# A change to a kernel

A Trainium2 kernel in raw Bass. Each change is traced through the code before it is run; then its result is given, and at the end why.

## The inputs

The reference program's inputs, by name, type and shape:

~~~text
x: float32 [8, 512, 512]
ctx_768: float32 [8, 512, 384]
L0_attn_ln_gamma: float32 [512]
L0_attn_ln_beta: float32 [512]
L0_attn_w_qkv: float32 [512, 3072]
L0_attn_w_out: float32 [1024, 512]
L0_attn_log_temp: float32 [1]
L0_xattn_Wq: float32 [512, 512]
L0_xattn_bq: float32 [512]
L0_xattn_Wk: float32 [384, 512]
L0_xattn_bk: float32 [512]
L0_xattn_Wv: float32 [384, 512]
L0_xattn_bv: float32 [512]
L0_xattn_Wo: float32 [512, 512]
L0_xattn_bo: float32 [512]
L0_ffn_W_fc: float32 [2048, 512]
L0_ffn_b_fc: float32 [2048]
L0_ffn_A_fc: float32 [16, 512]
L0_ffn_B_fc: float32 [2048, 16]
L0_ffn_W_proj: float32 [512, 2048]
L0_ffn_b_proj: float32 [512]
L0_ffn_A_proj: float32 [16, 2048]
L0_ffn_B_proj: float32 [512, 16]
~~~

## The kernel

This version passes the check below. Parts that the changes do not touch are left out, as marked.

~~~python
from contextlib import ExitStack
import numpy as np
import concourse.bass as bass
from concourse import mybir
P = 128
F32, BF16, F16 = mybir.dt.float32, mybir.dt.bfloat16, mybir.dt.float16
I8, I32 = mybir.dt.int8, mybir.dt.int32
ALU = mybir.AluOpType
ACT = mybir.ActivationFunctionType
AX = mybir.AxisListType
ABSMAX = bass.bass_isa.ReduceOp.absmax
NB, T, D = 8, 512, 512
NT, KC = T // P, D // P
H, DH = 16, 64
INNER = H * DH
PAIRS = INNER // P
QKV_UNITS = 2 * PAIRS + 2 * NT
DC, CC = 384, 384 // P
XD = 32
G = P // XD
# ... lines 21 to 23 left out
LN_EPS = 1e-5
CLAMP = 10000.0
# ... lines 26 to 32 stand in the diff
START_AT = tuple((0, 2, 4)[n % 3] for n in range(2 * LEAD))
CLIP_SPAN = 64.0
# ... lines 35 to 39 left out
class Chain:
    def __init__(self, eng, sem, per, at, base=0):
        self.eng, self.sem, self.per, self.at, self.n, self.base = eng, sem, per, at, 0, base
    def step(self, ins):
        self.n += 1
        ins.then_inc(self.sem, 1)
    def wait(self):
        self.eng.wait_ge(self.sem, self.at * self.per + self.base + self.n)
    def link(self, ins):
        self.step(ins)
        self.wait()
    def end(self):
        assert self.n == self.per, (self.n, self.per)
def decoder(nc, x, ctx_768, g_ln, b_ln, w_qkv, w_out, log_temp, Wq, bq, Wk, bk, Wv, bv, Wo, bo,
            W_fc, b_fc, A_fc, B_fc, W_proj, b_proj, A_proj, B_proj, out):
    tok = lambda a: a.rearrange("(t p) d -> p t d", p=P)
    col = lambda a: a.rearrange("(k p) -> p k", p=P)
    chunk = lambda a: a.rearrange("(k p) n -> p k n", p=P)
# ... lines 58 to 63 left out
    x1_scr = scratch("x1_scr", (NB, P, NT, D), F32)
    half_scr = [scratch(f"half{n}_scr", (NB * KC, P, T), F16) for n in range(4)]
    v_scr = scratch("v_scr", (NB * KC, P, NT, P), F32)
# ... lines 67 to 69 left out
    x2_scr = scratch("x2_scr", (NB, P, NT, D), F32)
    with ExitStack() as ctx:
        def sb(name, shape, dt):
# ... lines 73 to 79 stand in the diff
            def __init__(self, at=0):
                self.at = at
            def __call__(self, dt, *dims):
                size = {F32: 4, I32: 4, BF16: 2, F16: 2, I8: 1}[dt]
                n = int(np.prod(dims))
                words = (n * size + 3) // 4
                a = arena[:, self.at:self.at + words]
                self.at += words
                assert self.at <= ARENA, self.at
                if dt != F32:
                    a = a.bitcast(dt)
                a = a[:, 0:n]
                if len(dims) == 2:
                    return a.rearrange("p (a b) -> p a b", a=dims[0])
                if len(dims) == 3:
                    return a.rearrange("p (a b c) -> p a b c", a=dims[0], b=dims[1])
                if len(dims) == 4:
                    return a.rearrange("p (a b c d) -> p a b c d", a=dims[0], b=dims[1], c=dims[2])
                return a
        ident = sb("ident", [P, P], F32)
        identb = sb("identb", [P, P], BF16)
        identh = sb("identh", [P, P], F16)
# ... lines 102 to 104 left out
        scale = sb("scale", [P, 12], F32)
# ... lines 106 to 113 left out
        C_QKV, C_DOTS, C_O, C_Y, NEG_SD, C_OFF, C_FC, C_PROJ, B_FCS, B_PROJS, C_HW = range(11)
# ... lines 115 to 117 left out
        bet = sb("bet", [P, KC], F32)
# ... lines 119 to 134 left out
        dve_step = sem("dve_step")
# ... lines 136 to 138 left out
        def S(name):
            if name not in names:
                names[name] = sem(name)
            return names[name]
# ... lines 143 to 169 left out
            "rs_tile": H * NT,
            **{f"dq_stored{s}": 16 for s in range(4)},
        }
        def hold(e):
            e.sem_inc(S(f"held_{e.engine.name}"), 1)
# ... lines 175 to 177 left out
        def batches(e, body):
            with e.Fori(0, NB // 2) as j:
                body(j * 2, 0)
                body(j * 2 + 1, 1)
        def batches_peeled(e, body):
            for b in (0, 1):
                body(b, b)
            with e.Fori(1, NB // 2 - 1) as j:
                body(j * 2, 0)
                body(j * 2 + 1, 1)
            for b in (NB - 2, NB - 1):
                body(b, b % 2)
        def through(e, body):
            body(0, 0)
            with e.Fori(0, NB // 2 - 1) as j:
# ... lines 193 to 195 left out
        def is_batch(b, n):
            return isinstance(b, int) and b == n
        def ahead(e, load, store):
            load(0, 0)
            with e.Fori(0, NB // 2 - 1) as j:
# ... lines 201 to 206 left out
        cB = Carve()
        xB = cB(F32, 2, NT, D)
        hB = cB(F32, 2, KC, T)
        wqkv_f = cB(F32, KC, 3 * INNER)
# ... lines 211 to 226 stand in the diff
        hqC = cC(BF16, 2, KC, T)
        cD = Carve()
        hqD = cD(BF16, 2, KC, T)
        q8D = cD(I8, 8, T)
        qkvD = cD(BF16, 2, QKV_UNITS, T)
        cE = Carve()
        qE = cE(BF16, PAIRS, T)
        kE = cE(BF16, PAIRS, T)
        dq8 = cE(I8, 4, NT, T)
        ymax = cE(F32, 4, NT)
        m8 = cE(I8, 4, NT)
        negm_b = cE(F32, 2, H * NT)
        sum_b = cE(F32, 2, H * NT)
        e_dump = cE(BF16, 2 * NT, T)
        cF = Carve(max(cD.at, cE.at))
        floor_row = cF(F32, T)
        sum_back = cF(F32, NB * H * NT)
        log_sum = cF(F32, NB * H * NT)
        cG = Carve()
# ... lines 246 to 250 left out
        negm_g = cG(F32, 2, H * NT)
        KEPT = NB * PAIRS - PAIRS // 2
# ... lines 253 to 258 stand in the diff
                return oG_last[:, m, :] if m < PAIRS // 2 else oG[:, n - PAIRS // 2, :]
            return oG[:, n, :] if isinstance(n, int) else oG[:, bass.ds(n, 1), :].rearrange("p a t -> p (a t)")
        PT = [bank[:, 2 * s:2 * s + 2, :].rearrange("p a b -> p (a b)").bitcast(BF16)
              .rearrange("p (j i) -> p j i", j=NT) for s in (0, 1)]
        cH = Carve(NT * INNER)
# ... lines 264 to 266 left out
        cI = Carve(cH.at)
        Wq_s = cI(F32, KC, D)
        bq16 = cI(F32, KC)
        x1_odd = cI(F32, NT, D)
        y8 = cI(I8, NT, D)
        assert cI.at <= cG.at - KEPT * T
        x1_of = [Carve(at)(F32, NT, D) for at in (NT * INNER // 2, 0, NT * INNER, NT * INNER + NT * D)]
        x1_of[1] = x1_odd
        assert NT * INNER + 2 * NT * D <= cH.at
        cQ = Carve(cG.at - KEPT * T + NB * NT * D)
        x1T = cQ(F32, 2, KC, T)
        q32 = cQ(F32, KC, T)
        q_halves = cQ(F16, 2, 2, KC, T)
        cX = Carve()
        X_END = ARENA - 42 * 256
# ... lines 282 to 332 left out
        assert cW.at <= ARENA - 42 * 256
        cK = Carve(ARENA - 42 * 256)
        Wo_s = cK(F32, KC, D)
        bo_s = cK(F32, D)
        oK = cK(F32, 2, KC, T)
        xK = cK(F32, 2, NT, D)
# ... lines 339 to 342 left out
        def _(sp):
            with nc.allow_non_contiguous_dma(reason="one column of 512 numbers"):
                sp.dma_start(gam[:, :], col(g_ln)).then_inc(const_in, 16)
                sp.dma_start(bet[:, :], col(b_ln)).then_inc(const_in, 16)
            sp.dma_start(ltemp[:, :], log_temp.rearrange("(a b) -> a b", a=1).broadcast_to([P, 1])
# ... lines 348 to 350 left out
            def load_x(b):
                sp.dma_start(xB[:, b % 2], tok(x[b])).then_inc(S(f"x_in{b % 2}"), 16)
# ... lines 353 to 366 stand in the diff
                    sp.wait_ge(S("h8_done"), b - 1)
                sp.dma_start(hC[:, b % 2], h_scr[b]).then_inc(S(f"h_in{b % 2}"), 16)
# ... lines 369 to 371 left out
            for b in range(NB):
# ... lines 373 to 379 stand in the diff
                if b == NB - 1:
                    sp.wait_ge(S("z_turned"), NB * NT)
# ... lines 382 to 394 stand in the diff
                rows = lambda w, r: w.rearrange("(p a) d -> p (a d)", p=P)[:, KC * D * r:KC * D * (r + 1)]
# ... lines 396 to 406 left out
            def at4(scr, b):
# ... lines 408 to 416 stand in the diff
            def store_qkv(b, par):
# ... lines 418 to 423 left out
            def load_pair(b, p):
                sp.wait_ge(S("rs_tile"), (b * H + 2 * p + 2) * NT)
                src = at4(qkv_scr, b)
                sp.dma_start(qE[:, p, :], src[:, p, :]).then_inc(S(f"sc_in{p}"), 16)
                sp.dma_start(kE[:, p, :], src[:, PAIRS + p, :]).then_inc(S(f"sc_in{p}"), 16)
            def store_dq(b, h):
# ... lines 430 to 444 stand in the diff
            def load_dq(b, h):
# ... lines 446 to 457 left out
            def heads_dma(b, par):
                more = not is_batch(b, NB - 1)
# ... lines 460 to 472 left out
            sp.dma_start(Wq_s, chunk(Wq)).then_inc(S("wI_in"), 16)
            with nc.allow_non_contiguous_dma(reason="a column of 512 numbers"):
                sp.dma_start(bq16, col(bq)).then_inc(S("wI_in"), 16)
# ... lines 476 to 480 left out
            for b in range(NB):
                sp.wait_ge(S("x1_ready"), b + 1)
                sp.dma_start(x1_scr[b], x1_of[b % 4]).then_inc(S("x1_stored"), 16)
                sp.wait_ge(S("split_done"), (NB + b) * KC + KC)
# ... lines 485 to 505 left out
            def load_v(i, par):
# ... lines 507 to 509 left out
                sp.dma_start(vX[:, par], at4(v_scr, i)).then_inc(S(f"vX_in{par}"), 16)
# ... lines 511 to 531 left out
            def load_rec(i, par):
                sp.wait_ge(S("rec_stored"), i * 16 + 16)
                hold(sp)
                for g in range(G):
                    row = rec_scr[i, g:g + 1, :] if isinstance(i, int) else rec_scr[bass.ds(i, 1), g, :]
                    sp.dma_start(recB[XD * g:XD * g + XD, par, :], row.broadcast_to([XD, T])).then_inc(S(f"rec_in{par}"), 16)
# ... lines 538 to 564 left out
            sp.dma_start(bnat_f, chunk(B_fc)).then_inc(S("ranks_in"), 16)
            sp.dma_start(bnat_p, chunk(B_proj)).then_inc(S("ranks_in"), 16)
# ... lines 567 to 572 left out
            sp.dma_start(Wo_s, chunk(Wo)).then_inc(S("wI_in"), 16)
            sp.dma_start(bo_s, bo.rearrange("(a n) -> a n", a=1).broadcast_to([P, D])).then_inc(S("wI_in"), 16)
# ... lines 575 to 594 left out
            with nc.allow_non_contiguous_dma(reason="a column of 2048 numbers"):
                sp.dma_start(bf_s[:, :], col(b_fc)).then_inc(const_in, 16)
            sp.dma_start(bp_s, b_proj.rearrange("(a n) -> a n", a=1).broadcast_to([P, D])).then_inc(const_in, 16)
# ... lines 598 to 624 left out
        def _(pool):
# ... lines 626 to 628 left out
            for m in (ident, identb, identh):
# ... lines 630 to 635 left out
            for name, n in START.items():
                pool.sem_inc(S(name), n)
# ... lines 638 to 650 left out
            batches(pool, widen)
# ... lines 652 to 657 stand in the diff
            barrier(pool, 7)
# ... lines 659 to 667 left out
            with pool.Fori(0, GROUPS // 4 - 1) as j:
# ... lines 669 to 674 left out
        def _(pe):
            mm = nc.tensor.matmul
            pe.wait_ge(const_made, 7)
            def turn_z(b):
                if b:
                    pe.wait_ge(S("h_ready"), b * KC)
                for t in range(NT):
                    pe.wait_ge(S("z_ready"), b * NT + t + 1)
# ... lines 683 to 727 stand in the diff
                        last = mm(dst, wqkv_q[:, k, P * u:P * u + P], hq[:, k, :],
                                  start=k == 0, stop=k == KC - 1)
                    else:
                        t, n = (u - 2 * PAIRS) // 2, (u - 2 * PAIRS) % 2
                        c0 = 2 * INNER + 512 * n
                        last = mm(dst, hq[:, k, P * t:P * t + P], wqkv_q[:, k, c0:c0 + 512],
# ... lines 734 to 743 left out
            batches(pe, qkv_size)
# ... lines 745 to 753 left out
            def size_scores(b, par, p, t):
# ... lines 755 to 758 left out
                for n in (0, 1):
                    r = slice(DH * n, DH * n + DH)
                    last = mm(bank[:, 4 + 2 * (t % 2) + n, :], qkvD[r, par, p, P * t:P * t + P],
# ... lines 762 to 771 left out
            with pe.Fori(0, NB // 2 - 1) as j:
# ... lines 773 to 778 left out
            barrier(pe, 5)
# ... lines 780 to 793 stand in the diff
                pe.wait_ge(S("aTG_done"), b * H + s + 1)
# ... lines 795 to 799 left out
            def values_of_head(b, par, h):
# ... lines 801 to 805 left out
                for j in range(NT):
                    last = mm(bank[r:r + DH, 4 + (h // 2) % 4, :], vG[:, par, j, DH * (h % H):DH * (h % H) + DH],
# ... lines 808 to 833 left out
            pe.wait_ge(S("wI_in"), 16 * 6)
# ... lines 835 to 902 left out
            def group(i, r):
                for c in range(NT):
                    scores = not (isinstance(i, int) and i * G + c + LEAD >= NB * H)
# ... lines 906 to 938 left out
            pe.wait_ge(S("wI_in"), 16 * 8)
# ... lines 940 to 1027 left out
            def hidden(b, par, s):
# ... lines 1029 to 1037 left out
                mm(dst, Bt_f[:, P * s:P * s + P], tS[:, par, :], start=False, stop=True).then_inc(S("fc_mm"), 1)
# ... lines 1039 to 1053 left out
            def ffn(b, par):
# ... lines 1055 to 1066 left out
                mm(bank[:, 6, :], group_sum[:, :], u32, start=True, stop=True).then_inc(S("proj_mm"), 1)
# ... lines 1068 to 1070 left out
                for t in range(NT):
                    mm(bank[:, t, :], uS[:, P * t:P * t + P], Bt_p, start=False, stop=True).then_inc(S("out_mm"), 1)
# ... lines 1073 to 1077 left out
            batches_peeled(pe, ffn)
            barrier(pe, 13)
        @block.scalar
        def _(act):
            A = nc.scalar.activation
            for par in (0, 1):
                act.wait_ge(S(f"x_in{par}"), 16)
            for k in range(KC):
                act.dma_start(wqkv_f[:, k, :], chunk(w_qkv)[:, k, :]).then_inc(S("wA_in"), 16)
            act.dma_start(wout_f, chunk(w_out)).then_inc(S("wA_in"), 16)
            def h_out(b):
                act.wait_ge(S("z_turned"), b * NT + NT)
                if b >= 2:
                    act.wait_ge(S(f"h_stored{b % 2}"), 16 * (b // 2))
                    act.wait_ge(S("h_peak"), b - 1)
                for k in range(KC):
# ... lines 1094 to 1126 stand in the diff
                    act.wait_ge(S("qkv_mm"), b * DUOS + DUOS + d + 1)
                    act.wait_ge(S("qkv_conv"), b * DUOS + d + 1)
                    A(q8D[:, 2 * (d % 4):2 * (d % 4) + 2, :], bank[:, 2 * (d % 2):2 * (d % 2) + 2, :], ACT.Identity,
                      bias=floor_c[:, :], scale=fac[:, C_QKV:C_QKV + 1]).then_inc(S("qkv_evac"), 1)
            batches(act, qkv_out)
# ... lines 1132 to 1137 stand in the diff
                    act.wait_ge(S("negm_ready"), b * H + h + 1)
                    for t in range(NT):
                        c = NT * h + t
# ... lines 1141 to 1147 stand in the diff
            A(sum_back, log_sum, ACT.Exp, scale=-1.0).then_inc(S("log_done"), 1)
            barrier(act, 6)
            def pair_out(b, p):
                act.wait_ge(S("pvG_mm"), b * H + 16 + 2 * p + 2)
                A(pair_of_o(b * PAIRS + p), bank[:, 4 + p % 4, :], ACT.Copy).then_inc(S("oG_evac"), 1)
            def weigh(b, par):
                for s in range(H):
# ... lines 1155 to 1158 left out
                    for t in range(NT):
                        c = NT * s + t
                        A(eG[:, s % 2, t, :], dqG[:, s % 4, t, :], ACT.Exp, bias=negm_g[:, par, c:c + 1],
                          scale=exp_scale).then_inc(S("eG_done"), 1)
                    if s % 2 and not (is_batch(b, 0) and s < 5):
# ... lines 1164 to 1168 left out
            for b in range(NB):
                for t in range(NT):
# ... lines 1171 to 1177 stand in the diff
                    if k == 0 and b >= 2:
                        act.wait_ge(S("q_mm"), (b - 1) * KC)
                    A(x1T[:, b % 2, k, :], bank[:, k, :], ACT.Copy).then_inc(S("x1T_done"), 1)
            def queries_out(b):
                for o in range(KC):
                    act.wait_ge(S("q_mm"), b * KC + o + 1)
                    if b:
                        act.wait_ge(S("split_done"), (NB + b - 1) * KC + o + 1)
                    A(q32[:, o, :], bank[:, 4 + o, :], ACT.Identity, bias=bq16[:, o:o + 1], scale=HALF
# ... lines 1187 to 1193 left out
            def sums_out(i, par):
# ... lines 1195 to 1197 left out
                A(sumS[:, par], bank[:, 7, :], ACT.Copy).then_inc(S("sumS_done"), 1)
            def values_out(i, r):
# ... lines 1200 to 1202 left out
                A(oX[:, r, :], bank[:, 6, :], ACT.Copy).then_inc(S("oX_evac"), 1)
            def max_turned(i, par):
                act.wait_ge(S("nmT_mm"), i + 1)
                A(nmT[:, par, :], turned_max, ACT.Copy).then_inc(S("nmT_ready"), 1)
            def group(i, r):
                for c in range(NT):
# ... lines 1209 to 1214 left out
                    for a in (0, 1):
                        act.wait_ge(S("sT_mm"), i * 8 + 2 * c + a + 1)
                        A(eT[:, r % 2, 2 * a:2 * a + 2, c, :], bank[:, 2 + 2 * a:4 + 2 * a, :], ACT.Exp,
                          scale=XSCALE / HALF ** 2).then_inc(S("eX_done"), 1)
# ... lines 1219 to 1232 left out
            def quantise_weight(n, k):
                for q in range(4):
                    act.wait_ge(S(f"wJ_in{q}"), 16 * n + 16)
                    r = slice(QW * q, QW * q + QW)
                    A(wn8[:, r], wn[:, r], ACT.Identity, scale=inv[:, k:k + 1]).then_inc(S("w8_done"), 1)
            def widen_weight(dst):
                for q in range(4):
                    r = slice(QW * q, QW * q + QW)
                    A(dst[:, r], wn8[:, r], ACT.Copy).then_inc(S("wnh_ready"), 1)
# ... lines 1242 to 1266 left out
            def x2_turned_out(b, k):
# ... lines 1268 to 1271 left out
                A(x2T[:, k, :], bank[:, 7, :], ACT.Copy, scale=HALF).then_inc(S("x2T_done"), 1)
            def hidden(b, par):
                for f in range(FC):
# ... lines 1275 to 1278 left out
                    A(gel[:, f % 4, :], bank[:, 4 + f % 2, :], ACT.Gelu, bias=bf_s[:, f:f + 1],
                      scale=fac[:, C_FC:C_FC + 1]).then_inc(S("gel_done"), 1)
# ... lines 1281 to 1283 left out
            for k in range(KC):
                act.wait_ge(S("x2_turned"), k + 1)
                A(x2T[:, k, :], bank[:, 5 + (42 + k) % 3, :], ACT.Copy, scale=HALF).then_inc(S("x2T_done"), 1)
# ... lines 1287 to 1289 left out
        def _(dve):
            V = nc.vector
            one = [0]
            def link(ins):
                one[0] += 1
                ins.then_inc(dve_step, 1)
                dve.wait_ge(dve_step, one[0])
# ... lines 1297 to 1310 left out
            def reduced(n):
                dve.sem_inc(peak_ready, 1)
# ... lines 1313 to 1323 left out
            dve.sem_inc(peak_ready, 1)
# ... lines 1325 to 1345 left out
            def norm_factors(ch):
# ... lines 1347 to 1354 left out
                ch.link(V.tensor_scalar(rstd[:, :].bitcast(I32), newton[:, :].bitcast(I32), -1.0, float(0x5F3759DF),
                                        ALU.mult, ALU.add))
                for _ in range(3):
                    ch.link(V.tensor_tensor(newton[:, :], rstd[:, :], rstd[:, :], ALU.mult))
                    ch.link(V.scalar_tensor_tensor(newton[:, :], newton[:, :], -0.5, var_eps[:, :], ALU.mult, ALU.mult))
                    ch.link(V.scalar_tensor_tensor(rstd[:, :], newton[:, :], 1.5, rstd[:, :], ALU.add, ALU.mult))
# ... lines 1361 to 1363 left out
            def normed(dst, src, t):
                return V.tensor_scalar(dst, src, mv[:, t, 0:1], rstd[:, t:t + 1], ALU.subtract, ALU.mult)
            def first_norm(b):
                ch = Chain(dve, S("norm_step"), NORM, b)
# ... lines 1368 to 1371 left out
                ch.end()
            def gamma_beta():
                dve.wait_ge(apeak_ready, 1)
                power_of_two(S_GAMMA, S_BETA + 1)
                for n, (v, k) in enumerate(((gam, S_GAMMA), (bet, S_BETA))):
# ... lines 1377 to 1384 stand in the diff
            def weight_peaks():
# ... lines 1386 to 1388 left out
                dve.sem_inc(peak_ready, 1)
# ... lines 1390 to 1393 left out
                link(V.tensor_scalar(w8[:, 0:3 * INNER], wqkv_f[:, k, :], iv(S_WQKV), None, ALU.mult))
                link(V.tensor_copy(wqkv_q[:, k, :], w8[:, 0:3 * INNER]))
# ... lines 1396 to 1421 stand in the diff
                    weight_scales()
                if b in (3, 4):
                    quantise_wqkv(2 * b - 6)
# ... lines 1425 to 1431 stand in the diff
            reduced(3)
# ... lines 1433 to 1435 left out
            def quantise_h(b, par):
                dve.wait_ge(S(f"h_in{par}"), b * 8 + 16 - 8 * par)
                V.tensor_scalar(h8C, hC[:, par].rearrange("p a b -> p (a b)"), iv(S_H), FLOOR, ALU.mult, ALU.add
# ... lines 1439 to 1441 left out
                V.tensor_copy(hqC[:, par].rearrange("p a b -> p (a b)"), h8C).then_inc(S("hq_ready"), 1)
# ... lines 1443 to 1450 stand in the diff
                    s = 2 * (u % 4)
# ... lines 1452 to 1456 left out
                    if u == QH // 2 and not is_batch(b, NB - 1):
                        quantise_h(b + 1, 1 - par)
            batches_peeled(dve, size_qkv)
# ... lines 1460 to 1466 left out
            with dve.Fori(0, NB) as b:
# ... lines 1468 to 1482 left out
            link(V.memset(floor_row, FLOOR))
            link(V.tensor_scalar(floor_row, floor_row, fac[:, C_OFF:C_OFF + 1], None, ALU.mult))
# ... lines 1485 to 1490 left out
            def pair_max(b, par, p, step):
                s = 2 * p % 4
                m_pair = m8[:, s:s + 2, :].rearrange("p a b -> p (a b)")
                if step == 0:
                    dve.wait_ge(S("dq_done"), b * (H * NT) + 8 + NT * (2 * p + 2))
                    V.tensor_copy(m_pair, ymax[:, s:s + 2, :].rearrange("p a b -> p (a b)")).then_inc(S("m_ready"), 1)
                else:
# ... lines 1498 to 1503 stand in the diff
                    dve.wait_ge(S(f"dq_stored{s}"), b * 64 + 16 * (h // 4) + 16)
                    dve.wait_ge(S("sum_done"), b * H + h + 1)
# ... lines 1506 to 1512 stand in the diff
                            if h:
# ... lines 1514 to 1521 stand in the diff
            through(dve, quantise)
# ... lines 1523 to 1526 left out
            link(V.tensor_scalar(scale[:, both], apeak[:, both], 1.0 / 127, None, ALU.mult))
            link(V.tensor_scalar(fac[:, C_FC:C_PROJ + 1], scale[:, both], 1.0 / HALF, None, ALU.mult))
            link(V.reciprocal(inv[:, both], scale[:, both]))
# ... lines 1530 to 1538 left out
            link(V.scalar_tensor_tensor(log_sum, sum_back, -1.0, log_sum, ALU.add, ALU.add))
            link(V.tensor_tensor(neg_m[:, :], neg_m[:, :], log_sum, ALU.subtract))
# ... lines 1541 to 1552 left out
            def floor_weights(b, par):
                for s in range(H):
# ... lines 1555 to 1559 left out
                    V.tensor_scalar(aG[:, s % 2].rearrange("p t j -> p (t j)"), eG[:, s % 2].rearrange("p t j -> p (t j)"),
                                    iv(S_ATTN), 128.5 + 2.0 ** -16, ALU.mult, ALU.add).then_inc(S("aG_done"), NT)
# ... lines 1562 to 1612 left out
            dve.wait_ge(S("wI_in"), 16 * 6)
            V.tensor_scalar(bq16, bq16, HALF, None, ALU.mult).then_inc(S("b16_ready"), 1)
# ... lines 1615 to 1625 left out
            def split_queries(b):
# ... lines 1627 to 1629 left out
                for o in range(KC):
                    dve.wait_ge(S("q_evac"), b * KC + o + 1)
                    ch.link(V.tensor_copy(q_halves[:, b % 2, 0, o, :], q32[:, o, :]))
                    V.tensor_tensor(q_halves[:, b % 2, 1, o, :], q32[:, o, :], q_halves[:, b % 2, 0, o, :], ALU.subtract
                                    ).then_inc(S("split_done"), 1)
# ... lines 1635 to 1651 left out
            def max_pair(h, mp, hs, u, at=0):
                dve.wait_ge(S("sX_mm"), h * 2 + u + 1)
                V.tensor_reduce(mxX[:, mp, hs, 2 * u:2 * u + 2], bank[:, at:at + 2, :], AX.X, ALU.max).then_inc(S("sX_red"), 1)
            def split_max(i, mp, first, second):
# ... lines 1656 to 1666 left out
                if second:
                    ch.link(V.tensor_tensor(by_tile(restX), by_tile(negX), slots[:, :, :, 0], ALU.subtract))
                    ch.link(V.tensor_copy(slots[:, :, :, 1], by_tile(restX)))
                    V.tensor_tensor(slots[:, :, :, 2], by_tile(restX), slots[:, :, :, 1], ALU.subtract).then_inc(S("nm_ready"), 1)
# ... lines 1671 to 1728 left out
            dve.wait_ge(S("wI_in"), 16 * 8)
# ... lines 1730 to 1755 left out
            def halves_of_a(n):
# ... lines 1757 to 1761 left out
                V.scalar_tensor_tensor(low(dst), low(src), HALF, low(dst), ALU.mult, ALU.subtract).then_inc(S("w_moved_dve"), 1)
            def halves_of_b():
                dve.wait_ge(S("w_moved_act"), 5)
                for r in (1, 3):
                    q = slice(32 * r, 32 * r + 32)
                    V.tensor_tensor(Bt_f[q, :], bfull_f[q, :], Bt_f[q, :], ALU.subtract).then_inc(S("w_moved_dve"), 1)
                    V.tensor_tensor(Bt_p[q, :], bfull_p[q, :], Bt_p[q, :], ALU.subtract).then_inc(S("w_moved_dve"), 1)
# ... lines 1769 to 1778 left out
            def split_x2(ch, b, par, k):
                dve.wait_ge(S("x2T_done"), b * KC + k + 1)
                ch.link(V.tensor_copy(xh[:, par, k, :], x2T[:, k, :]))
                V.tensor_tensor(xl[:, par, k, :], x2T[:, k, :], xh[:, par, k, :], ALU.subtract).then_inc(S("xl_done"), 1)
            def split_ranks(ch, b, par):
                dve.wait_ge(S("rank_mm"), b + 2)
                ch.link(V.tensor_scalar(tS[:, par, :], bank[:, 7, :], 1.0 / HALF, None, ALU.mult))
                V.scalar_tensor_tensor(tS[64:P, par, :], bank[64:P, 7, :], 1.0 / HALF, tS[64:P, par, :], ALU.mult,
                                       ALU.subtract).then_inc(S("tS_ready"), 1)
# ... lines 1788 to 1797 left out
            def split_hidden(ch, b, f):
                dve.wait_ge(S("gel_done"), b * FC + 2 + f + 1)
                ch.link(V.tensor_scalar(gh[:, f % 8, :], gel[:, f % 4, :], HALF, None, ALU.mult))
                V.scalar_tensor_tensor(gl[:, f % 8, :], gel[:, f % 4, :], HALF, gh[:, f % 8, :], ALU.mult,
                                       ALU.subtract).then_inc(S("gl_done"), 1)
            def split(b, par):
# ... lines 1804 to 1824 left out
                V.scalar_tensor_tensor(uS[64:P, :], bank[64:P, 6, :], 1.0 / HALF, uS[64:P, :], ALU.mult,
                                       ALU.subtract).then_inc(S("uS_ready"), 1)
                for t in range(NT):
                    dve.wait_ge(S("out_mm"), b * NT + t + 1)
                    V.scalar_tensor_tensor(x2[:, par, t, :], bank[:, t, :], fac[:, C_PROJ:C_PROJ + 1], x2[:, par, t, :],
                                           ALU.mult, ALU.add).then_inc(S("out_evac"), 1)
# ... lines 1831 to 1862 left out
~~~

## The check

Each version is built for the chip and then run in the instruction-level simulator with its race detector on. The run must end, and the outputs must be finite and agree with the reference within bounds. A version can fail by a data race, a semaphore race, a deadlock, NaN or inf, wrong values, a read of memory that it has not written, or a refusal by the build. The simulator fills memory that was never written with NaN and refuses most reads of bytes that still belong to an earlier tile. The race detector takes semaphore waits and drains, with what follows from them, as order. Queue order serves between TensorE's matmuls and transposes, except in the row-tile case below; on another engine it does not order a compute instruction's write after an earlier compute instruction's read, whatever the distance. It also counts as data races, when nothing orders them, two engines on one PSUM bank and 32-partition quadrant, reads included; two matmuls from different row tiles of one tiling mode into one bank and quadrant; and two Pool instructions in which different Q7 cores both read or both write the same 16 partitions, the cores being counted from each operand's start partition. A wait on an engine's compute instruction covers its earlier compute instructions. Most reads of SBUF or PSUM bytes last written under another tensor's name are refused, padding included.

## Change 1, to the kernel above

~~~diff
--- before.py
+++ after.py
@@ -26,7 +26,6 @@
 XSCALE = float(XD) ** -0.5
 HALF = 16.0
 DUOS = QKV_UNITS // 2
-UNITS_K = CC + NT + KC
 NEXT_AT = (7, 9, 11, 13)
 GROUPS = NB * H // G
 LEAD = 5
@@ -73,7 +72,7 @@
             return ctx.enter_context(nc.sbuf_tensor(name, shape, dt))
         def sem(name):
             return ctx.enter_context(nc.semaphore(name))
-        ARENA = 190 * 1024 // 4
+        ARENA = 196 * 1024 // 4
         arena = sb("arena", [P, ARENA], F32)
         bank = ctx.enter_context(nc.psum_tensor("bank", [P, 8, 512], F32))
         class Carve:
@@ -211,16 +210,10 @@
         wout_f = cB(F32, PAIRS, D)
         w_parts = Carve(cB.at - KC * 3 * INNER - PAIRS * D)(F32, NB, KC * D)
         w8 = cB(I8, 4096)
-        Wk_s = cB(F32, CC, D)
-        Wv_s = cB(F32, CC, D)
-        bk16 = cB(F32, KC)
-        bv_s = cB(F32, D)
         cx = cB(F32, 2, NT, DC)
-        cxT = cB(F32, CC, T)
-        t32 = cB(F32, KC, T)
-        k_halves = cB(F16, 2, KC, T)
-        vI = cB(F32, NT, D)
-        assert cB.at <= ARENA - (24 + 8) * 256
+        KEEP_AT = ARENA - (24 + 8) * 256 - NB * CC * T
+        assert cB.at <= KEEP_AT
+        cxT = Carve(KEEP_AT)(F32, NB * CC, T)
         cC = Carve()
         hC = cC(F32, 2, KC, T)
         h8C = cC(I8, KC * T)
@@ -253,6 +246,15 @@
         oG = cG(F32, KEPT, T)
         oG_last = vG[:, 0].rearrange("p t n -> p (t n)").bitcast(F32).rearrange("p (a t) -> p a t", t=T)
         assert cG.at <= ARENA - 8 * 256
+        c6 = Carve(max(cD.at, cE.at, cF.at))
+        Wk_s = c6(F32, CC, D)
+        Wv_s = c6(F32, CC, D)
+        bk16 = c6(F32, KC)
+        bv_s = c6(F32, D)
+        t32 = c6(F32, KC, T)
+        k_halves = c6(F16, 2, KC, T)
+        vI = c6(F32, NT, D)
+        assert c6.at <= KEEP_AT
         def pair_of_o(n):
             if isinstance(n, int) and n >= NB * PAIRS - PAIRS:
                 m = n - (NB * PAIRS - PAIRS)
@@ -353,14 +355,8 @@
             def load_ctx(b):
                 sp.dma_start(cx[:, b % 2], tok(ctx_768[b])).then_inc(S(f"c_in{b % 2}"), 16)
             load_ctx(0)
-            sp.dma_start(Wv_s, chunk(Wv)).then_inc(S("wI_in"), 16)
             load_x(0)
             load_x(1)
-            sp.wait_ge(S("wI_in"), 16)
-            sp.dma_start(Wk_s, chunk(Wk)).then_inc(S("wI_in"), 16)
-            with nc.allow_non_contiguous_dma(reason="a column of 512 numbers"):
-                sp.dma_start(bk16, col(bk)).then_inc(S("wI_in"), 16)
-            sp.dma_start(bv_s, bv.rearrange("(a n) -> a n", a=1).broadcast_to([P, D])).then_inc(S("wI_in"), 16)
             load_ctx(1)
             def load_h(b):
                 if b >= 2:
@@ -373,7 +369,7 @@
                 if b + 2 < NB:
                     sp.wait_ge(S("z_turned"), b * NT + NT)
                     load_x(b + 2)
-                    sp.wait_ge(S("kv_mm"), b * UNITS_K + CC)
+                    sp.wait_ge(S("kv_mm"), b * CC + CC)
                     load_ctx(b + 2)
                 sp.wait_ge(S("h_ready"), b * KC + KC)
                 sp.dma_start(h_scr[b], hB[:, b % 2]).then_inc(S(f"h_stored{b % 2}"), 16)
@@ -382,13 +378,6 @@
                     for n in (0, 1):
                         sp.wait_ge(S(f"h_stored{n}"), 16)
                         load_h(n)
-                sp.wait_ge(S("v_ready"), b * NT + NT)
-                for o in range(KC):
-                    sp.dma_start(v_scr[b * KC + o], vI[:, :, P * o:P * o + P]).then_inc(S("v_stored"), 16)
-                sp.wait_ge(S("split_done"), b * KC + KC)
-                for n in (0, 1):
-                    sp.dma_start(half_scr[2 + n][b * KC:b * KC + KC].rearrange("o p t -> p o t"), k_halves[:, n]
-                                 ).then_inc(S("k_stored"), 16)
             for n in (0, 1):
                 sp.wait_ge(S(f"h_stored{n}"), 16 * NB // 2)
             def load_part(n):
@@ -408,9 +397,12 @@
                 return scr[b] if isinstance(b, int) else scr[bass.ds(b, 1)].rearrange("a p k t -> p (a k) t")
             sp.wait_ge(S("hq_stored0"), 16 + 16 * NB // 2)
             sp.wait_ge(S("hq_stored1"), 16 + 16 * NB // 2)
-            sp.wait_ge(S("v_stored"), 64 * NB)
-            sp.wait_ge(S("k_stored"), 32 * NB)
             barrier(sp, 3)
+            sp.dma_start(Wv_s, chunk(Wv)).then_inc(S("wI_in"), 16)
+            sp.dma_start(Wk_s, chunk(Wk)).then_inc(S("wI_in"), 16)
+            with nc.allow_non_contiguous_dma(reason="a column of 512 numbers"):
+                sp.dma_start(bk16, col(bk)).then_inc(S("wI_in"), 16)
+            sp.dma_start(bv_s, bv.rearrange("(a n) -> a n", a=1).broadcast_to([P, D])).then_inc(S("wI_in"), 16)
             def load_hq(b, par):
                 sp.wait_ge(S("qkv_mm"), b * DUOS + 1)
                 sp.dma_start(hqD[:, par], at4(hq_scr, b)).then_inc(S(f"h_in{par}"), 16)
@@ -430,15 +422,29 @@
                 sp.wait_ge(S("dq_done"), b * (H * NT) + 8 + 4 * h + 4)
                 dst = dq_scr[b * H + h] if isinstance(b, int) else dq_scr[bass.ds(b * H + h, 1)].rearrange("a p t j -> p (a t) j")
                 sp.dma_start(dst, dq8[:, h % 4]).then_inc(S(f"dq_stored{h % 4}"), 16)
+            def store_v(b):
+                sp.wait_ge(S("v_ready"), b * NT + NT)
+                for o in range(KC):
+                    sp.dma_start(v_scr[b * KC + o], vI[:, :, P * o:P * o + P]).then_inc(S("v_stored"), 16)
+            def store_k(b):
+                sp.wait_ge(S("split_done"), b * KC + KC)
+                for n in (0, 1):
+                    sp.dma_start(half_scr[2 + n][b * KC:b * KC + KC].rearrange("o p t -> p o t"), k_halves[:, n]
+                                 ).then_inc(S("k_stored"), 16)
             for p in range(PAIRS):
                 load_pair(0, p)
-            with sp.Fori(0, NB - 1) as b:
+            for b in range(NB):
                 for p in range(PAIRS):
                     store_dq(b, 2 * p)
                     store_dq(b, 2 * p + 1)
-                    load_pair(b + 1, p)
-            for h in range(H):
-                store_dq(NB - 1, h)
+                    if b + 1 < NB:
+                        load_pair(b + 1, p)
+                    if p == 2 and b:
+                        store_k(b - 1)
+                store_v(b)
+            store_k(NB - 1)
+            sp.wait_ge(S("v_stored"), 64 * NB)
+            sp.wait_ge(S("k_stored"), 32 * NB)
             for s in range(4):
                 sp.wait_ge(S(f"dq_stored{s}"), 16 + 16 * NB * H // 4)
             barrier(sp, 6)
@@ -652,6 +658,18 @@
             over_partitions(5, S_DOTS, S_DOTS + 1)
             barrier(pool, 5)
             over_partitions(6, S_WFC, S_WPROJ + 1)
+            def split_keys(b):
+                ch = Chain(pool, S("split_step"), KC, b)
+                for o in range(KC):
+                    pool.wait_ge(S("kv_evac"), NB * CC + b * KC + o + 1)
+                    if o == 0 and not is_batch(b, 0):
+                        pool.wait_ge(S("k_stored"), b * 32)
+                    ch.link(nc.gpsimd.tensor_copy(k_halves[:, 0, o, :], t32[:, o, :]))
+                    nc.gpsimd.tensor_tensor(k_halves[:, 1, o, :], t32[:, o, :], k_halves[:, 0, o, :], ALU.subtract
+                                            ).then_inc(S("split_done"), 1)
+                ch.end()
+            for b in range(NB):
+                split_keys(b)
             over_partitions(7, S_ATTN, S_ATTN + 1)
             barrier(pool, 6)
             over_partitions(8, S_O, S_O + 1)
@@ -683,45 +701,20 @@
                     for k in range(KC):
                         last = nc.tensor.transpose(bank[:, k, P * t:P * t + P], xB[:, b % 2, t, P * k:P * k + P], ident[:, :])
                     last.then_inc(S("z_turned"), 1)
-            def kv_bank(b, n):
-                before = b * UNITS_K + n - 4 if n >= 4 else (b - 1) * UNITS_K + (UNITS_K - 3 + n if n < 3 else UNITS_K - 4)
-                if before >= 0:
-                    pe.wait_ge(S("kv_evac"), before + 1)
-                return bank[:, 4 + n % 4, :]
             def turn_ctx(b):
                 pe.wait_ge(S(f"c_in{b % 2}"), 16 * (b // 2) + 16)
                 for k in range(CC):
-                    dst = kv_bank(b, k)
+                    n = b * CC + k
+                    if n >= 4:
+                        pe.wait_ge(S("kv_evac"), n - 3)
                     for t in range(NT):
-                        last = nc.tensor.transpose(dst[:, P * t:P * t + P], cx[:, b % 2, t, P * k:P * k + P], ident[:, :])
+                        last = nc.tensor.transpose(bank[:, 4 + n % 4, P * t:P * t + P], cx[:, b % 2, t, P * k:P * k + P], ident[:, :])
                     last.then_inc(S("kv_mm"), 1)
-            def ctx_values(b):
-                for t in range(NT):
-                    dst = kv_bank(b, CC + t)
-                    if t == 0:
-                        pe.wait_ge(S("kv_evac"), b * UNITS_K + CC)
-                    for k in range(CC):
-                        last = mm(dst, cxT[:, k, P * t:P * t + P], Wv_s[:, k, :], start=k == 0, stop=k == CC - 1)
-                    last.then_inc(S("kv_mm"), 1)
-            def ctx_keys(b):
-                for o in range(KC):
-                    dst = kv_bank(b, CC + NT + o)
-                    for k in range(CC):
-                        last = mm(dst, Wk_s[:, k, P * o:P * o + P], cxT[:, k, :], start=k == 0, stop=k == CC - 1)
-                    last.then_inc(S("kv_mm"), 1)
-            turn_ctx(0)
-            pe.wait_ge(S("wI_in"), 16)
-            ctx_values(0)
-            turn_z(0)
-            pe.wait_ge(S("wI_in"), 16 * 4)
-            ctx_keys(0)
-            for b in range(1, NB):
+            for b in range(NB):
                 turn_ctx(b)
                 turn_z(b)
-                ctx_values(b)
-                ctx_keys(b)
             pe.wait_ge(S("h_ready"), NB * KC)
-            pe.wait_ge(S("kv_evac"), NB * UNITS_K)
+            pe.wait_ge(S("kv_evac"), NB * CC)
             def qkv_unit(hq, dst, u):
                 for k in range(KC):
                     if u < 2 * PAIRS:
@@ -780,14 +773,31 @@
             def scores(h, t, dst):
                 r = slice(DH * (h % 2), DH * (h % 2) + DH)
                 return mm(dst, qE[r, h // 2, P * t:P * t + P], kE[r, h // 2, :], start=True, stop=True)
-            with pe.Fori(0, NB) as b:
+            def kv_step(b, p, k):
+                t = p // 2
+                if p % 2 == 0:
+                    dst = bank[:, 4 + t % 2, :]
+                    if k == 0 and b * NT + t >= 2:
+                        pe.wait_ge(S("v_ready"), b * NT + t - 1)
+                    last = mm(dst, cxT[:, b * CC + k, P * t:P * t + P], Wv_s[:, k, :], start=k == 0, stop=k == CC - 1)
+                else:
+                    dst = bank[:, 6 + t % 2, :]
+                    if k == 0 and b * KC + t >= 2:
+                        pe.wait_ge(S("kv_evac"), NB * CC + b * KC + t - 1)
+                    last = mm(dst, Wk_s[:, k, P * t:P * t + P], cxT[:, b * CC + k, :], start=k == 0, stop=k == CC - 1)
+                if k == CC - 1:
+                    last.then_inc(S("kv_mm"), 1)
+            pe.wait_ge(S("wI_in"), 16 * 4)
+            for b in range(NB):
                 for h in range(H):
                     if h % 2 == 0:
                         pe.wait_ge(S(f"sc_in{h // 2}"), b * 32 + 32)
                     for t in range(NT):
-                        pe.wait_ge(S("dq_done"), b * (H * NT) + NT * h + t + 1)
-                        last = scores(h, t, bank[:, 4 * (h % 2) + t, :])
-                        last.then_inc(S("rs_tile"), 1)
+                        pe.wait_ge(S("dq_done"), b * (H * NT) + NT * h + t + 1 + 4)
+                        scores(h, t, bank[:, t, :]).then_inc(S("rs_tile"), 1)
+                        n = NT * (h % 2) + t
+                        if n in (1, 4, 7):
+                            kv_step(b, h // 2, n // 3)
             barrier(pe, 6)
             def weights_turned(b, s):
                 pe.wait_ge(S("aG_done"), b * (H * NT) + 8 + NT * s + NT)
@@ -1094,33 +1104,14 @@
                     A(hB[:, b % 2, k, :], bank[:, k, :], ACT.Identity, bias=bet[:, k:k + 1], scale=gam[:, k:k + 1]
                       ).then_inc(S("h_ready"), 1)
             def ctx_turned_out(b):
-                for n in range(CC):
-                    act.wait_ge(S("kv_mm"), b * UNITS_K + n + 1)
+                for n in range(b * CC, b * CC + CC):
+                    act.wait_ge(S("kv_mm"), n + 1)
                     A(cxT[:, n, :], bank[:, 4 + n % 4, :], ACT.Copy).then_inc(S("kv_evac"), 1)
-            def values_kept(b):
-                for n in range(CC, CC + NT):
-                    act.wait_ge(S("kv_mm"), b * UNITS_K + n + 1)
-                    if n == CC and b:
-                        act.wait_ge(S("v_stored"), 64 * b)
-                    A(vI[:, n - CC, :], bank[:, 4 + n % 4, :], ACT.Copy).then_inc(S("kv_evac"), 1)
-            def keys_kept(b):
-                for o in range(KC):
-                    n = CC + NT + o
-                    act.wait_ge(S("kv_mm"), b * UNITS_K + n + 1)
-                    if b:
-                        act.wait_ge(S("split_done"), (b - 1) * KC + o + 1)
-                    A(t32[:, o, :], bank[:, 4 + n % 4, :], ACT.Identity, bias=bk16[:, o:o + 1], scale=HALF
-                      ).then_inc(S("kv_evac"), 1)
-            ctx_turned_out(0)
-            values_kept(0)
-            act.wait_ge(S("b16_ready"), 1)
-            h_out(0)
-            keys_kept(0)
-            for b in range(1, NB):
+            for b in range(NB):
                 ctx_turned_out(b)
+                if b == 0:
+                    act.wait_ge(S("b16_ready"), 1)
                 h_out(b)
-                values_kept(b)
-                keys_kept(b)
             barrier(act, 3)
             def qkv_out(b, par):
                 for d in range(DUOS):
@@ -1132,6 +1123,12 @@
             barrier(act, 5)
             exp_scale = nc.scalar.alloc_register("exp_scale")
             nc.scalar.load(exp_scale, scale[0:1, S_DOTS:S_DOTS + 1].bitcast(I32))
+            def keys_kept(b, o):
+                act.wait_ge(S("kv_mm"), NB * CC + b * PAIRS + 2 * o + 2)
+                if not is_batch(b, 0):
+                    act.wait_ge(S("split_done"), b * KC + o + 1 - KC)
+                A(t32[:, o, :], bank[:, 6 + o % 2, :], ACT.Identity, bias=bk16[:, o:o + 1], scale=HALF
+                  ).then_inc(S("kv_evac"), 1)
             def sums(b, par):
                 for h in range(H):
                     act.wait_ge(S("sum_done"), b * H + 4 + h - 1)
@@ -1141,7 +1138,10 @@
                         last = A(e_dump[:, NT * (h % 2) + t, :], dq8[:, h % 4, t, :], ACT.Exp, bias=negm_b[:, par, c:c + 1],
                                  scale=exp_scale, accum_out=sum_b[:, par, c:c + 1])
                     last.then_inc(S("sum_done"), 1)
-            batches(act, sums)
+                    if h % 4 == 3:
+                        keys_kept(b, h // 4)
+            act.wait_ge(S("b16_ready"), 2)
+            batches_peeled(act, sums)
             act.wait_ge(S("rows_kept"), NB)
             A(log_sum, row_sum[:, :], ACT.Ln).then_inc(S("log_done"), 1)
             act.wait_ge(S("log_done"), 1)
@@ -1171,7 +1171,7 @@
                     act.wait_ge(S("y_mm"), b * NT + t + 1)
                     A(y_of[b][:, t, :], bank[:, 4 * (b % 2) + t, :], ACT.Copy).then_inc(S("y_evac"), 1)
             barrier(act, 8)
-            act.wait_ge(S("b16_ready"), 2)
+            act.wait_ge(S("b16_ready"), 3)
             def x1_turned_out(b):
                 for k in range(KC):
                     act.wait_ge(S("x1_turned"), b * KC + k + 1)
@@ -1377,8 +1377,7 @@
                     g8 = gam8[:, KC * n:KC * n + KC]
                     link(V.tensor_scalar(g8, v[:, :], iv(k), None, ALU.mult))
                     link(V.tensor_scalar(v[:, :], g8, sc(k), None, ALU.mult))
-                dve.wait_ge(S("wI_in"), 16 * 4)
-                V.tensor_scalar(bk16, bk16, HALF, None, ALU.mult).then_inc(S("b16_ready"), 1)
+                dve.sem_inc(S("b16_ready"), 1)
             def h_peak(b):
                 dve.wait_ge(S("h_ready"), b * KC + KC)
                 amax(stats[:, b:b + 1], hB[:, b % 2], AX.XY).then_inc(S("h_peak"), 1)
@@ -1396,26 +1395,11 @@
             def quantise_wout():
                 link(V.tensor_scalar(w8[:, :], wout_f.rearrange("p a b -> p (a b)"), iv(S_WOUT), None, ALU.mult))
                 link(V.tensor_copy(wout_q.rearrange("p a b -> p (a b)"), w8[:, :]))
-            def bias_values(b):
-                for t in range(NT):
-                    dve.wait_ge(S("kv_evac"), b * UNITS_K + CC + t + 1)
-                    V.tensor_tensor(vI[:, t, :], vI[:, t, :], bv_s, ALU.add).then_inc(S("v_ready"), 1)
-            def split_keys(b):
-                ch = Chain(dve, S("split_step"), KC, b)
-                if b:
-                    dve.wait_ge(S("k_stored"), 32 * b)
-                for o in range(KC):
-                    dve.wait_ge(S("kv_evac"), b * UNITS_K + CC + NT + o + 1)
-                    ch.link(V.tensor_copy(k_halves[:, 0, o, :], t32[:, o, :]))
-                    V.tensor_tensor(k_halves[:, 1, o, :], t32[:, o, :], k_halves[:, 0, o, :], ALU.subtract
-                                    ).then_inc(S("split_done"), 1)
-                ch.end()
             first_norm(0)
             gamma_beta()
             for b in range(NB - 1):
                 h_peak(b)
                 first_norm(b + 1)
-                bias_values(b)
                 if b == 2:
                     weight_peaks()
                 if b == 3:
@@ -1425,7 +1409,6 @@
                     quantise_wqkv(2 * b - 5)
                 if b == 5:
                     quantise_wout()
-                split_keys(b)
             h_peak(NB - 1)
             dve.wait_ge(S("h_peak"), NB)
             link(amax(peak[:, S_H:S_H + 1], stats[:, 0:NB]))
@@ -1443,8 +1426,6 @@
             for n in (0, 1):
                 dve.wait_ge(S(f"h_stored{n}"), 16 * NB // 2)
             quantise_h(0, 0)
-            bias_values(NB - 1)
-            split_keys(NB - 1)
             def size_qkv(b, par):
                 for u in range(QH):
                     dve.wait_ge(S("qkv_sized"), b * QH + u + 1)
@@ -1498,6 +1479,11 @@
                     dve.wait_ge(S("m_ready"), b * PAIRS + p + 1)
                     V.tensor_scalar(negm_b[:, par, 2 * NT * p:2 * NT * (p + 1)], m_pair, fac[:, NEG_SD:NEG_SD + 1], None,
                                     ALU.mult).then_inc(S("negm_ready"), 2)
+            def values_kept(b, t):
+                dve.wait_ge(S("kv_mm"), NB * CC + b * PAIRS + 2 * t + 1)
+                if t == 0 and not is_batch(b, 0):
+                    dve.wait_ge(S("v_stored"), b * 64)
+                V.tensor_tensor(vI[:, t, :], bank[:, 4 + t % 2, :], bv_s, ALU.add).then_inc(S("v_ready"), 1)
             def quantise(b, par):
                 for h in range(H):
                     s = h % 4
@@ -1506,7 +1492,7 @@
                     for t in range(NT):
                         dve.wait_ge(S("rs_tile"), b * (H * NT) + H * NT + NT * h + t + 1)
                         hold(dve)
-                        V.tensor_tensor_reduce(dq8[:, s, t, :], bank[:, 4 * (h % 2) + t, :], floor_row,
+                        V.tensor_tensor_reduce(dq8[:, s, t, :], bank[:, t, :], floor_row,
                                                fac[:, C_DOTS:C_DOTS + 1], -3.0e38, ALU.add, ALU.max,
                                                accum_out=ymax[:, s, t:t + 1]).then_inc(S("dq_done"), 1)
                         if h % 2 == 0 and t in (0, 1) and not (is_batch(b, 0) and h == 0):
@@ -1514,8 +1500,12 @@
                                 pair_max(b, par, h // 2 - 1, t)
                             else:
                                 pair_max(b - 1, 1 - par, PAIRS - 1, t)
+                        if h % 4 == 3 and t == 0:
+                            values_kept(b, h // 4)
                     if h == 5 and not is_batch(b, 0):
                         keep_rows(b - 1, 1 - par)
+            dve.wait_ge(S("wI_in"), 16 * 4)
+            V.tensor_scalar(bk16, bk16, HALF, None, ALU.mult).then_inc(S("b16_ready"), 1)
             dve.wait_ge(S("part_sized"), NB)
             link(amax(peak[:, S_WFC:S_WPROJ + 1], w_peak[:, :].rearrange("p (w n) -> p w n", w=2)))
             dve.sem_inc(peak_ready, 1)
~~~

### Trace

**Step 1. Hunks in order.**
- UNITS_K is removed and ARENA goes from 190 to 196 KiB per partition.
- Carve B loses the key/value buffers. `cxT` becomes NB*CC chunks at `KEEP_AT`. `c6` holds Wk_s, Wv_s, bk16, bv_s, t32, k_halves and vI.
- SP: weight loads move behind `barrier(sp, 3)`; `store_v` and `store_k` join an unrolled score loop.
- Pool: gets `split_keys`.
- PE: phase B only transposes the context; `kv_step` adds projections in banks 4 to 7, and scores shrink to banks 0 to 3.
- ACT: `keys_kept` goes into `sums`, which is now peeled; b16_ready's later wait becomes 3.
- DVE: `values_kept` goes into `quantise`; b16_ready is raised in gamma_beta, then by the bk16 scaling.

**Step 2. Space, in words.** ARENA = 50176, so KEEP_AT = 50176 - 8192 - 12288 = 29696. Carve B is 4096 + 4096 + 12288 + 4096 + 1024 + 3072 = 28672, so its assert holds by 4 KiB. cD ends at 2048 + 1024 + 12288 = 15360, cE at 8468, cF at 16896. c6 adds 1536 + 1536 + 4 + 512 + 3·2048 = 9732 and ends at 26628. cxT occupies 29696..41984, exactly below the 32·256 words kept at the top. The whole SBUF sum cannot be formed. The skill's SBUF page gives about 208 KiB usable; the arena takes 196, leaving 12 for small tensors.

**Step 3. Does c6 land on live bytes?** cx (25600..28672) and w8 (24576..25600) are phase B buffers; both are finished before barrier 3 by their consumers' order. w_parts covers 8192..24576, so parts 4 to 7 (16384 up) lie under c6. Their reader is in left-out lines. What is printed: qkvD (3072..15360) already lies on parts 0 to 3 in the phase after barrier 3, which points to sizing before it. No printed line shows a later read of parts 4 to 7. This stays the least visible place.

**Step 4. Phase B.** Units n = b*3 + k use bank 4 + n%4. n = 4 waits kv_evac 1, i.e. unit 0 evacuated; n = 23 waits 20. ACT waits `n + 1` and writes a distinct cxT chunk. load_ctx(2) waits kv_mm 3, all of batch 0's transposes. ACT order is ctx(0), b16_ready 1, h_out(0), ctx(1); PE order is ctx, z, ctx, z. turn_ctx(1) needs only kv_evac 1 and 2, available before h_out(0). No cycle. Do gam and bet lose their order? `link` waits for completion before `dve.sem_inc(S("b16_ready"), 1)`, so they do not.

**Step 5. Score banks.** Tile n waits dq_done ≥ n + 5. The store's offset `8 + 4*h + 4` shows a start value of 8, so tile 4 waits 9, i.e. tile 0 read. Even and odd heads use row tiles 0..63 and 64..127, and now share bank t. Is that a row-tile race? The matmul of tile n-4 raises rs_tile, DVE waits on it and raises dq_done, PE waits on that. Semaphores therefore separate the two writers. DVE's read of bank t is ordered with the next write by the same chain.

**Step 6. kv_step counts.** n = 4(h%2) + t in (1, 4, 7) gives k = 0, 1, 2 once per pair. p even is value t = p/2, p odd is key o. kv_mm after pair p is 24 + 8b + p + 1; values_kept waits 24 + 8b + 2t + 1, keys_kept 24 + 8b + 2o + 2. Both match.

Values alternate banks 4 and 5: t = 2 waits v_ready 1; b = 1, t = 0 waits 3, which is value 2 of batch 0 in bank 4. Keys alternate 6 and 7: b = 1, o = 1 waits kv_evac 24 + 4, key 3 of batch 0 in bank 7. Each accumulation has its bank to itself, so the interleaved score `start=True` clears no bits of it (the skill's PSUM page: only the output's bank × quadrants). Phase B data in cxT is ordered by `pe.wait_ge(S("kv_evac"), NB * CC)`.

**Step 7. Evacuation and reuse.** values_kept takes one PSUM input, an SBUF bias and an SBUF output: legal on DVE. vI reuse waits v_stored 64b, four stores of 16. t32[o] reuse waits split_done 4(b-1) + o + 1; that increment sits on the subtraction, the later reader. k_halves reuse waits k_stored 32b, two stores of 16. split_keys reads and writes SBUF only, all from partition 0, so each Q7 core keeps its own partitions. Its copy-to-subtract dependency is closed by `ch.link`, four links per batch as `end` demands.

**Step 8. Weights.** PE and DVE both wait wI_in 64, the sum of exactly four DMAs; further ones come later on SP. bk16 is scaled before `through`, and ACT waits b16_ready 2; the later bias makes it 3. The counts agree.

**Step 9. Can the five loops deadlock?** Batch b, p = 2: SP waits in store_k(b-1) for split_done 4b. That needs keys_kept(b-1, 3), after ACT's head 15 of b-1, which needs pair 7's negm, made at DVE (b, h = 0, t = 1). DVE there needs pairs loaded in batch b-1 and dq stores already issued. store_dq(b, 5) needs sums of head 1 at most, which come after keys_kept(b-1, 3). keys_kept(b-1, 3) needs split(b-2, 3), whose own stores lie further back. store_v(b) needs v_ready 4b + 4, raised at head 15, t = 0, ahead of store_dq(b, 15)'s data. values_kept(b, 0) at head 3 needs store_v(b-1), already issued. PE's key o waits key o-2, eight heads earlier, while ACT trails DVE by few heads. The chains all point backwards.

**Step 10. Ends of the phase.** SP waits v_stored 512 and k_stored 256 before barrier 6, so the DRAM copies are complete. Pool finishes split_keys before over_partitions(7); the last split needs only ACT's last head and store_k(6), both reachable. batches_peeled gives par = b % 2 throughout, as before.

**Step 11. Forecast.** No fault follows from the printed lines. The riskiest new access is the reuse of banks 0 to 3 by both row tiles, closed by `pe.wait_ge(S("dq_done"), b * (H * NT) + NT * h + t + 1 + 4)`. The remaining doubt is c6 over parts 4 to 7, with left-out readers. The forecast is a pass.

Verdict before the run: it passes the check (chance of passing: 75 in 100).

### Result

The version passed the check. It also gave the right result on a Trainium2 chip.

## Why change 1 passed

A near version failed with a data race:

~~~text
RaceCondition: Single-core race (core 0)
READ(bet) without proper synchronization with prior op WRITE(bet) which is DVE instruction #60, but this READ is only synchronized with DVE instructions through #48.
Prior Instruction I-15500 : DVE TensorScalarPtr wait:S[dve_step]>=35 out=[dt.float32@bet_set:[[4, 128], [1, 4]]] in=[dt.int8@gam8_set+4:[[8, 128], [1, 4]], dt.float32@scale_set+1:[[12, 128], [1, 1]]] op0=AluOpType.mult reverse0=False op1=AluOpType.bypass reverse1=False apply_transpose=False is_tensor_scalar_addr=False is_scalar_tensor_tensor=False is_tensor_tensor_scan=False negate_second_output=False  update:S[dve_step]++1
[cut]
~~~

From that version to this one:

~~~diff
--- before.py
+++ after.py
@@ -1110,4 +1110,6 @@
             for b in range(NB):
                 ctx_turned_out(b)
+                if b == 0:
+                    act.wait_ge(S("b16_ready"), 1)
                 h_out(b)
             barrier(act, 3)
@@ -1139,5 +1141,5 @@
                     if h % 4 == 3:
                         keys_kept(b, h // 4)
-            act.wait_ge(S("b16_ready"), 1)
+            act.wait_ge(S("b16_ready"), 2)
             batches_peeled(act, sums)
             act.wait_ge(S("rows_kept"), NB)
@@ -1170,5 +1172,5 @@
                     A(y_of[b][:, t, :], bank[:, 4 * (b % 2) + t, :], ACT.Copy).then_inc(S("y_evac"), 1)
             barrier(act, 8)
-            act.wait_ge(S("b16_ready"), 2)
+            act.wait_ge(S("b16_ready"), 3)
             def x1_turned_out(b):
                 for k in range(KC):
@@ -1376,4 +1378,5 @@
                     link(V.tensor_scalar(g8, v[:, :], iv(k), None, ALU.mult))
                     link(V.tensor_scalar(v[:, :], g8, sc(k), None, ALU.mult))
+                dve.sem_inc(S("b16_ready"), 1)
             def h_peak(b):
                 dve.wait_ge(S("h_ready"), b * KC + KC)
~~~

The riskiest place is ACT's first read of `gam` and `bet` in `h_out(0)`, as the scale and bias of its `A(...)`. DVE writes both in `gamma_beta` through `link`.

In the kernel before the change, `act.wait_ge(S("b16_ready"), 1)` before `h_out(0)` gave the order. Its increment sat on the scaling of `bk16`, issued after those links. The change moves that scaling, with the weight loads it waits for, to a phase after `h_out`, so the order had to be made again.

The passing version does it with `dve.sem_inc(S("b16_ready"), 1)` at the end of `gamma_beta` and `act.wait_ge(S("b16_ready"), 1)` under `if b == 0:`. Each `link` waits on `dve_step` before DVE goes on, so the bare increment follows the completed write of `bet`.

The near version lacks both lines. Its message names READ(bet) against WRITE(bet), DVE instruction #60, with order only through #48. The write printed, `gam8_set+4` times `scale_set+1` into `bet_set`, is the second trip's `link(V.tensor_scalar(v[:, :], g8, sc(k), None, ALU.mult))`. The reader is cut from the message. The only printed read of `bet` outside DVE is the bias in `h_out`, and the wait that repairs it stands before `h_out(0)`.

The deciding rule is the check's: semaphore waits and what follows from them count as order. The architecture page likewise has engines synchronise only through semaphores.

The trace in hindsight. The forecast was right. Step 4 decided it: it asked whether `gam` and `bet` lose their order and closed that with `link` before `dve.sem_inc(S("b16_ready"), 1)`. It did not quote the matching ACT wait as the other half, though it placed "b16_ready 1" between `ctx(0)` and `h_out(0)`. Step 8 counted the second and third increments, and the waits for 2 and 3, correctly.



Step 11 ranked the reuse of banks 0 to 3 as riskiest; the near run points to `bet` instead. Step 3 rested on left-out readers of `w_parts`, and step 2 could not form the full SBUF sum. The pass settles both for this version, as the build and the check accepted it; the separate chip run gave the right result.

To carry over. When an instruction that carries a semaphore increment is moved to a later phase, list every earlier write on that engine that the old wait also covered, such as `gam` and `bet` here, and check that an increment and a wait still stand before their first reader.
